# A change to a kernel

A Trainium2 kernel in Tile. Each change is traced through the code before it is run; then its result is given, and at the end why.

## The reference

~~~python
import numpy as np
import jax
import jax.numpy as jnp
def _softmax(x, axis=-1):
    return jax.nn.softmax(x, axis=axis)
def _gelu(x):
    return jax.nn.gelu(x, approximate=True)
def _silu(x):
    return jax.nn.silu(x)
def _sigmoid(x):
    return jax.nn.sigmoid(x)
def _layernorm(x, axis=-1, eps=1e-05):
    m = jnp.mean(x, axis=axis, keepdims=True)
    v = jnp.var(x, axis=axis, keepdims=True)
    return (x - m) / jnp.sqrt(v + eps)
def _scatter_add(tgt, idx, src, axis=0):
    return tgt.at[idx].add(src)
def _segment_sum(src, seg, n):
    return jax.ops.segment_sum(src, seg, n)
kernel_name = 'mk_gnn_preln_d1_gnn_r8_e49cb8'
def setup_inputs(seed: int=0):
    np.random.seed(seed)
    _w = jnp.asarray
    def _rec_inputs():
        import jax
        import jax.numpy as jnp
        _gk = jax.random.key(seed)
        x = -0.0003713 + 1 * jax.random.normal(jax.random.fold_in(_gk, 1), (6250, 256), jnp.float32)
        src = jax.random.randint(jax.random.fold_in(_gk, 2), (100000,), 0, 6250, jnp.int32)
        dst = jax.random.randint(jax.random.fold_in(_gk, 3), (100000,), 0, 6250, jnp.int32)
        _o = jnp.argsort(dst, stable=True)
        src = src[_o]
        dst = dst[_o]
        return (x, src, dst)
    x, src, dst = _rec_inputs()
    def _L0_gnn_setup():
        import jax, jax.numpy as jnp
        import numpy as np
        N = 6250
        E = 100000
        C = 256
        NOUT = 64
        NL = 4
        def _glorot(key, shape):
            fan_in, fan_out = (shape[-2], shape[-1])
            lim = np.sqrt(6.0 / (fan_in + fan_out)).astype(np.float32)
            return jax.random.uniform(key, shape, jnp.float32, -lim, lim)
        key = jax.random.key(seed)
        ks = jax.random.split(key, 16)
        inp = {'x': jax.random.normal(ks[0], (N, C), jnp.float32), 'src': jax.random.randint(ks[1], (E,), 0, N, jnp.int32), 'dst': jax.random.randint(ks[2], (E,), 0, N, jnp.int32), 'W1s': _glorot(ks[3], (NL - 1, C, C)), 'b1s': jax.random.normal(ks[4], (NL - 1, C), jnp.float32) * 0.01, 'W2s': _glorot(ks[5], (NL - 1, C, C)), 'b2s': jax.random.normal(ks[6], (NL - 1, C), jnp.float32) * 0.01, 'W3s': _glorot(ks[7], (NL - 1, C, C)), 'b3s': jax.random.normal(ks[8], (NL - 1, C), jnp.float32) * 0.01, 'cW1': _glorot(ks[9], (C, C)), 'cb1': jax.random.normal(ks[10], (C,), jnp.float32) * 0.01, 'cW2': _glorot(ks[11], (C, NOUT)), 'cb2': jax.random.normal(ks[12], (NOUT,), jnp.float32) * 0.01, 'cW3': _glorot(ks[13], (NOUT, C)), 'cb3': jax.random.normal(ks[14], (C,), jnp.float32) * 0.01}
        return inp
    _L0_gnn_all = _L0_gnn_setup()
    _L0_gnn_in = {k: v for k, v in _L0_gnn_all.items() if k in ('W1s', 'b1s', 'W2s', 'b2s', 'W3s', 'b3s', 'cW1', 'cb1', 'cW2', 'cb2', 'cW3', 'cb3')}
    del _L0_gnn_all
    return {'x': x, 'src': src, 'dst': dst, 'L0_gnn_W1s': _L0_gnn_in['W1s'], 'L0_gnn_b1s': _L0_gnn_in['b1s'], 'L0_gnn_W2s': _L0_gnn_in['W2s'], 'L0_gnn_b2s': _L0_gnn_in['b2s'], 'L0_gnn_W3s': _L0_gnn_in['W3s'], 'L0_gnn_b3s': _L0_gnn_in['b3s'], 'L0_gnn_cW1': _L0_gnn_in['cW1'], 'L0_gnn_cb1': _L0_gnn_in['cb1'], 'L0_gnn_cW2': _L0_gnn_in['cW2'], 'L0_gnn_cb2': _L0_gnn_in['cb2'], 'L0_gnn_cW3': _L0_gnn_in['cW3'], 'L0_gnn_cb3': _L0_gnn_in['cb3']}
def reference(x, src, dst, L0_gnn_W1s, L0_gnn_b1s, L0_gnn_W2s, L0_gnn_b2s, L0_gnn_W3s, L0_gnn_b3s, L0_gnn_cW1, L0_gnn_cb1, L0_gnn_cW2, L0_gnn_cb2, L0_gnn_cW3, L0_gnn_cb3):
    import jax
    import jax.numpy as jnp
    def _L0_gnn_ref(x, src, dst, W1s, b1s, W2s, b2s, W3s, b3s, cW1, cb1, cW2, cb2, cW3, cb3):
        import jax, jax.numpy as jnp
        import numpy as np
        N = 6250
        E = 100000
        C = 256
        NOUT = 64
        NL = 4
        def _glorot(key, shape):
            fan_in, fan_out = (shape[-2], shape[-1])
            lim = np.sqrt(6.0 / (fan_in + fan_out)).astype(np.float32)
            return jax.random.uniform(key, shape, jnp.float32, -lim, lim)
        def agg(h):
            return jax.ops.segment_sum(h[src], dst, num_segments=N)
        for l in range(NL - 1):
            h = x + agg(x)
            h = jax.nn.relu(h @ W1s[l] + b1s[l])
            h = jax.nn.relu(h @ W2s[l] + b2s[l])
            x = h @ W3s[l] + b3s[l]
        h = x + agg(x)
        h = jax.nn.relu(h @ cW1 + cb1)
        h = jax.nn.relu(h @ cW2 + cb2)
        return h @ cW3 + cb3
    h = jnp.maximum(_layernorm(x, axis=-1), 0.0)
    x = x + _L0_gnn_ref(h, src, dst, L0_gnn_W1s, L0_gnn_b1s, L0_gnn_W2s, L0_gnn_b2s, L0_gnn_W3s, L0_gnn_b3s, L0_gnn_cW1, L0_gnn_cb1, L0_gnn_cW2, L0_gnn_cb2, L0_gnn_cW3, L0_gnn_cb3)
    return x
_drawn_inputs = setup_inputs
def setup_inputs(seed=0):
    import zlib
    import numpy as np
    out = dict(_drawn_inputs(seed))
    spreads = {}
    factors = {'x': 36.531,
     'L0_gnn_b1s': 64.0,
     'L0_gnn_b2s': 39.015,
     'L0_gnn_b3s': 29.823,
     'L0_gnn_cb1': 200.0,
     'L0_gnn_cb2': 200.0,
     'L0_gnn_cb3': 200.0}
    for name, (base, spread) in spreads.items():
        noise = np.random.default_rng([zlib.crc32(name.encode()), seed]).standard_normal(out[name].shape)
        drawn = base * np.exp(spread * noise) if base else spread * noise
        out[name] = jnp.asarray(drawn.astype(out[name].dtype))
    for name, factor in factors.items():
        out[name] = (out[name] * factor).astype(out[name].dtype)
    return out
~~~

## The kernel

This version passes the check below.

~~~python
from contextlib import ExitStack
import concourse.bass as bass
import concourse.tile as tile
from concourse import mybir
from concourse.masks import make_identity
from concourse._compat import with_exitstack
F32 = mybir.dt.float32
I32 = mybir.dt.int32
U8 = mybir.dt.uint8
AF = mybir.ActivationFunctionType
OP = mybir.AluOpType
PSUM = bass.MemoryType.PSUM
DRAM = bass.MemoryType.DRAM
P = 128
@with_exitstack
def kernel_body(
    ctx: ExitStack,
    tc: tile.TileContext,
    x: bass.AP,
    src: bass.AP,
    dst: bass.AP,
    W1s: bass.AP,
    b1s: bass.AP,
    W2s: bass.AP,
    b2s: bass.AP,
    W3s: bass.AP,
    b3s: bass.AP,
    cW1: bass.AP,
    cb1: bass.AP,
    cW2: bass.AP,
    cb2: bass.AP,
    cW3: bass.AP,
    cb3: bass.AP,
    out: bass.AP,
):
    nc = tc.nc
    N, C = x.shape
    (E,) = src.shape
    NLAYER = W1s.shape[0]
    NOUT = cW2.shape[1]
    EPS = 1e-5
    KC = C // P
    NT = -(-N // P)
    LAST = N - (NT - 1) * P
    EC = -(-E // P)
    NB = NT + 1
    NTILE = (E + NT * (P - 1)) // P
    GR = 16
    NSLOT = -(-(NTILE + 1) // GR) * GR
    AHEAD = 8
    GN = 4
    groups = [(t, min(GN, NT - t)) for t in range(0, NT, GN)]
    const = ctx.enter_context(tc.tile_pool(name="const", bufs=1))
    dram = ctx.enter_context(tc.tile_pool(name="dram", bufs=1, space=DRAM))
    ident = const.tile([P, P], F32, name="ident")
    make_identity(nc, ident)
    iota_lo = const.tile([P, P], F32, name="iota_lo")
    nc.gpsimd.iota(iota_lo, pattern=[[1, P]], base=0, channel_multiplier=0,
                   allow_small_or_imprecise_dtypes=True)
    eps = const.tile([P, 1], F32, name="eps")
    nc.vector.memset(eps, EPS)
    zrow = const.tile([1, C], F32, name="zrow")
    nc.vector.memset(zrow, 0.0)
    acc = const.tile([P, NT * C], F32, name="acc")
    idx = const.tile([P, NSLOT], I32, name="idx")
    lo = const.tile([P, NSLOT], F32, name="lo")
    off = const.tile([1, NSLOT], I32, name="off")
    slots = dram.tile([P * NSLOT, 1], I32, name="slots")
    tables = [dram.tile([N + 1, C], F32, name=f"table{l}") for l in range(NLAYER + 1)]
    for tb in tables:
        nc.scalar.dma_start(out=tb[N:N + 1, :], in_=zrow)
    def rows_io(ap, t0, n, sb, load):
        whole = n if t0 + n < NT or LAST == P else n - 1
        if whole:
            d = ap[t0 * P:(t0 + whole) * P, :].rearrange("(t p) c -> p t c", p=P)
            s = sb[:, :whole, :]
            nc.sync.dma_start(out=s if load else d, in_=d if load else s)
        if whole < n:
            d = ap[(t0 + whole) * P:N, :]
            s = sb[:LAST, whole, :]
            nc.sync.dma_start(out=s if load else d, in_=d if load else s)
    def load_x(pool, t0, n):
        xt = pool.tile([P, GN, C], F32, name="xt", bufs=3)
        if t0 + n == NT and LAST < P:
            nc.vector.memset(xt[:, n - 1, :], 0.0)
        rows_io(x, t0, n, xt, True)
        return xt
    acc3 = acc.rearrange("p (t c) -> p t c", c=C)
    def norm_relu(pool):
        for t0, n in groups:
            xt = load_x(pool, t0, n)
            for i in range(n):
                stats = pool.tile([P, nc.vector.BN_STATS_DIM], F32, name="stats")
                nc.vector.bn_stats(stats, xt[:, i, :])
                mv = pool.tile([P, nc.vector.BN_AGGR_DIM], F32, name="mv")
                nc.vector.bn_aggr(mv, stats)
                std = pool.tile([P, 1], F32, name="std")
                nc.scalar.activation(std, mv[:, 1:2], AF.Sqrt, bias=eps)
                rstd = pool.tile([P, 1], F32, name="rstd")
                nc.vector.reciprocal(rstd, std)
                h = pool.tile([P, C], F32, name="h")
                nc.vector.tensor_scalar(h, xt[:, i, :], mv[:, 0:1], rstd[:, 0:1],
                                        op0=OP.subtract, op1=OP.mult)
                nc.scalar.activation(acc3[:, t0 + i, :], h, AF.Relu)
            rows_io(tables[0], t0, n, acc3[:, t0:t0 + n, :], False)
    with tc.tile_pool(name="prep", bufs=1) as prep, tc.tile_pool(
        name="norm", bufs=2
    ) as norm, tc.tile_pool(
        name="prep_ps", bufs=2, space=PSUM
    ) as pps, tc.tile_pool(name="prep_ps1", bufs=1, space=PSUM) as pps1:
        fill = prep.tile([P, NSLOT], I32, name="fill")
        nc.vector.memset(fill, N * P)
        nc.sync.dma_start(
            out=slots.rearrange("(p t) one -> p (t one)", p=P), in_=fill
        )
        full, rest = divmod(E, EC)
        dst_i = prep.tile([P, EC], I32, name="dst_i")
        nc.vector.memset(dst_i, NT * P)
        src_i = prep.tile([P, EC], I32, name="src_i")
        nc.vector.memset(src_i, N)
        for a, e in ((dst_i, dst), (src_i, src)):
            nc.sync.dma_start(
                out=a[:full, :], in_=e[0:full * EC].rearrange("(p c) -> p c", c=EC)
            )
            if rest:
                nc.sync.dma_start(
                    out=a[full:full + 1, :rest],
                    in_=e[full * EC:E].rearrange("(p c) -> p c", p=1),
                )
        hi_i = prep.tile([P, EC], I32, name="hi_i")
        nc.vector.tensor_scalar(hi_i, dst_i, 7, None, op0=OP.arith_shift_right)
        hi = prep.tile([P, EC], F32, name="hi")
        nc.vector.tensor_copy(hi, hi_i)
        lo_i = prep.tile([P, EC], I32, name="lo_i")
        nc.vector.tensor_scalar(lo_i, dst_i, P - 1, None, op0=OP.bitwise_and)
        packed = prep.tile([P, EC], I32, name="packed")
        nc.vector.tensor_scalar(packed, src_i, 7, None, op0=OP.logical_shift_left)
        nc.vector.tensor_tensor(packed, packed, lo_i, OP.bitwise_or)
        ones = prep.tile([P, P], F32, name="ones")
        nc.vector.memset(ones, 1.0)
        ones_row = prep.tile([P, EC], F32, name="ones_row")
        nc.vector.memset(ones_row, 1.0)
        before_i = prep.tile([P, P], I32, name="before_i")
        nc.gpsimd.iota(before_i, pattern=[[1, P]], base=0, channel_multiplier=-1)
        before = prep.tile([P, P], F32, name="before")
        nc.vector.tensor_scalar(before, before_i, 0.0, None, op0=OP.is_gt)
        iota_t = prep.tile([P, NSLOT], F32, name="iota_t")
        nc.gpsimd.iota(iota_t, pattern=[[1, NSLOT]], base=0, channel_multiplier=0,
                       allow_small_or_imprecise_dtypes=True)
        eq = prep.tile([P, NB, EC], U8, name="eq")
        cnt = prep.tile([P, NB], F32, name="cnt")
        for b in range(NB):
            nc.vector.tensor_scalar(eq[:, b, :], hi, float(b), None, op0=OP.is_equal,
                                    op1=OP.add, accum_out=cnt[:, b:b + 1])
        tot = pps1.tile([P, NB], F32, name="tot")
        nc.tensor.matmul(tot, ones, cnt, start=True, stop=True)
        tiles_i = prep.tile([P, NB], I32, name="tiles_i")
        nc.vector.tensor_scalar(tiles_i, tot, float(P - 1), None, op0=OP.add)
        nc.vector.tensor_scalar(tiles_i, tiles_i, 7, None, op0=OP.arith_shift_right)
        tiles = prep.tile([P, NB], F32, name="tiles")
        nc.vector.tensor_copy(tiles, tiles_i)
        ends = prep.tile([P, NB], F32, name="ends")
        nc.vector.tensor_tensor_scan(ends, ones_row[:, :NB], tiles, 0.0, op0=OP.mult, op1=OP.add)
        base = prep.tile([P, NB], F32, name="base")
        nc.vector.tensor_sub(base, ends, tiles)
        nc.vector.tensor_scalar(base, base, float(P), -1.0, op0=OP.mult, op1=OP.add)
        prior = pps1.tile([P, NB], F32, name="prior")
        nc.tensor.matmul(prior, before, cnt, start=True, stop=True)
        nc.vector.tensor_add(base, base, prior)
        tot_t = pps1.tile([P, 1], F32, name="tot_t")
        nc.tensor.matmul(tot_t[:NB], cnt, ones[:, :1], start=True, stop=True)
        tt_i = prep.tile([P, 1], I32, name="tt_i")
        nc.vector.tensor_scalar(tt_i[:NB], tot_t[:NB], float(P - 1), None, op0=OP.add)
        nc.vector.tensor_scalar(tt_i[:NB], tt_i[:NB], 7, None, op0=OP.arith_shift_right)
        tt = prep.tile([P, 1], F32, name="tt")
        nc.vector.tensor_copy(tt[:NB], tt_i[:NB])
        start_t = pps1.tile([P, 1], F32, name="tot_t")
        nc.tensor.matmul(start_t[:NB], before[:NB, :NB], tt[:NB], start=True, stop=True)
        first = prep.tile([P, 1], F32, name="first")
        nc.vector.tensor_copy(first[:NB], start_t[:NB])
        begun = prep.tile([P, NSLOT], F32, name="begun")
        nc.vector.tensor_scalar(begun[:NT], iota_t[:NT], first[:NT, 0:1], None, op0=OP.is_ge)
        for s in range(0, NSLOT, 512):
            w = min(512, NSLOT - s)
            row = pps1.tile([1, 512], F32, name="row")
            nc.tensor.matmul(row[:, :w], ones[:NT, :1], begun[:NT, s:s + w], start=True, stop=True)
            nc.vector.tensor_scalar(off[:, s:s + w], row[:, :w], -1.0, float(C),
                                    op0=OP.add, op1=OP.mult)
        rank = prep.tile([P, EC], F32, name="rank")
        nc.vector.memset(rank, 0.0)
        for b in range(NB):
            run = pps.tile([P, EC], F32, name="run")
            nc.vector.tensor_tensor_scan(run, ones_row, eq[:, b, :], base[:, b:b + 1],
                                         op0=OP.mult, op1=OP.add)
            nc.vector.copy_predicated(rank, eq[:, b, :], run)
        slot = prep.tile([P, EC], I32, name="slot")
        nc.vector.tensor_copy(slot, rank)
        lane = prep.tile([P, EC], I32, name="lane")
        nc.vector.tensor_scalar(lane, slot, P - 1, None, op0=OP.bitwise_and)
        nc.vector.tensor_scalar(slot, slot, 7, None, op0=OP.arith_shift_right)
        addr = prep.tile([P, EC], I32, name="addr")
        nc.vector.scalar_tensor_tensor(addr, lane, float(NSLOT), slot, op0=OP.mult, op1=OP.add)
        scatters = []
        for c in range(EC):
            st = nc.gpsimd.indirect_dma_start(
                out=slots[:, :],
                out_offset=bass.IndirectOffsetOnAxis(ap=addr[:, c:c + 1], axis=0),
                in_=packed[:, c:c + 1],
                in_offset=None,
            )
            tc.declare_no_dep(st.ins, group="scatter", reason="each edge has a slot of its own")
            tc.add_to_no_dep_group("scatter", st.ins)
            scatters.append(st.ins)
        norm_relu(norm)
        held = prep.tile([P, NSLOT], I32, name="held")
        ld = nc.sync.dma_start(out=held, in_=slots.rearrange("(p t) one -> p (t one)", p=P))
        for st in scatters:
            tc.add_manual_dep(
                ld.ins, st.name,
                mybir.DependencyInfo(mybir.DependencyClass.Sync, mybir.DependencyReason.DATA),
                reason="the scatters don't wait for each other",
            )
        nc.vector.tensor_scalar(idx, held, 7, None, op0=OP.arith_shift_right)
        held_lo = prep.tile([P, NSLOT], I32, name="held_lo")
        nc.vector.tensor_scalar(held_lo, held, P - 1, None, op0=OP.bitwise_and)
        nc.vector.tensor_copy(lo, held_lo)
    wpool = ctx.enter_context(tc.tile_pool(name="weights", bufs=1))
    def load_w(name, ap):
        k = ap.shape[0] // P
        w = wpool.tile([P, k, ap.shape[1]], F32, name=name)
        nc.scalar.dma_start(out=w, in_=ap.rearrange("(k p) n -> p k n", p=P))
        return w
    def load_b(name, ap):
        n = ap.shape[0]
        p = min(n, P)
        t = wpool.tile([p, n // p], F32, name=name)
        with nc.allow_non_contiguous_dma(reason="a bias, by partition"):
            nc.scalar.dma_start(out=t, in_=ap.rearrange("(k p) -> p k", p=p))
        return t
    def load_bcast(name, ap):
        t = wpool.tile([P, C], F32, name=name)
        nc.scalar.dma_start(out=t, in_=bass.AP(tensor=ap.tensor, offset=ap.offset,
                                               ap=[[0, P], [1, C]]))
        return t
    layers = []
    for l in range(NLAYER):
        layers.append((
            load_w(f"w1_{l}", W1s[l]), load_b(f"b1_{l}", b1s[l]),
            load_w(f"w2_{l}", W2s[l]), load_b(f"b2_{l}", b2s[l]),
            load_w(f"w3_{l}", W3s[l]), load_bcast(f"b3_{l}", b3s[l]),
        ))
    cw3 = wpool.tile([NOUT, C], F32, name="cw3")
    nc.scalar.dma_start(out=cw3, in_=cW3)
    head = (load_w("cw1", cW1), load_b("cb1", cb1), load_w("cw2", cW2), load_b("cb2", cb2),
            cw3, load_bcast("cb3", cb3))
    work = ctx.enter_context(tc.tile_pool(name="work", bufs=2))
    gath = ctx.enter_context(tc.tile_pool(name="gath", bufs=24))
    hots = ctx.enter_context(tc.tile_pool(name="hots", bufs=AHEAD + 4))
    ps_e = ctx.enter_context(tc.tile_pool(name="ps_e", bufs=3, space=PSUM))
    ps_m = ctx.enter_context(tc.tile_pool(name="ps_m", bufs=5, space=PSUM))
    def aggregate(table):
        rows, hot, at = {}, {}, {}
        def ready(j):
            rows[j] = gath.tile([P, C], F32, name="rows")
            nc.gpsimd.indirect_dma_start(
                out=rows[j], out_offset=None, in_=table[:, :],
                in_offset=bass.IndirectOffsetOnAxis(ap=idx[:, j:j + 1], axis=0),
            )
            hot[j] = hots.tile([P, P], F32, name="hot")
            nc.vector.tensor_scalar(hot[j], iota_lo, lo[:, j:j + 1], None, op0=OP.is_equal)
        with tc.manual_schedule(engines={mybir.EngineType.DVE}):
            for j in range(AHEAD):
                ready(j)
            for j in range(NTILE):
                if j % GR == 0:
                    _, at = nc.values_load_multi_w_load_instructions(
                        off[0:1, j:j + GR], engines=[mybir.EngineType.DVE],
                        min_val=0, max_val=(NT - 1) * C,
                    )
                if j + AHEAD < NTILE:
                    ready(j + AHEAD)
                sums = ps_e.tile([P, C], F32, name="sums")
                nc.tensor.matmul(sums, hot.pop(j), rows.pop(j), start=True, stop=True)
                dest = acc[:, bass.ds(at[j % GR], C)]
                nc.vector.tensor_tensor(dest, dest, sums, OP.add)
    def dense(hin, k, w, b, m, width, name):
        mc = -(-m // P)
        mp = min(m, P)
        ht = work.tile([P, KC, GN * P], F32, name=name)
        for i in range(mc):
            ps = ps_m.tile([P, GN * P], F32, name="ps")
            for c in range(k):
                nc.tensor.matmul(ps[:mp, :width], w[:, c, i * P:i * P + mp], hin[:, c, :width],
                                 start=(c == 0), stop=(c == k - 1))
            nc.scalar.activation(ht[:mp, i, :width], ps[:mp, :width], AF.Relu, bias=b[:mp, i:i + 1])
        return ht
    def mlp(weights, mid, table):
        w1, b1, w2, b2, w3, b3 = weights
        for t0, n in groups:
            width = n * P
            ht = work.tile([P, KC, GN * P], F32, name="ht")
            for c in range(KC):
                ps = ps_m.tile([P, GN * P], F32, name="ps")
                for i in range(n):
                    nc.tensor.transpose(ps[:, i * P:(i + 1) * P],
                                        acc3[:, t0 + i, c * P:(c + 1) * P], ident)
                nc.vector.tensor_copy(ht[:, c, :width], ps[:, :width])
            h1 = dense(ht, KC, w1, b1, C, width, "h1")
            h2 = dense(h1, KC, w2, b2, mid, width, "h2")
            if table is None:
                xt = load_x(work, t0, n)
                nc.gpsimd.tensor_tensor(xt[:, :n, :], xt[:, :n, :],
                                        b3[:, None, :].to_broadcast([P, n, C]), OP.add)
                o = work.tile([P, GN, C], F32, name="o")
            for i in range(0, n, 2):
                m = min(2, n - i)
                ps = ps_m.tile([P, 2, C], F32, name="ps")
                for q in range(m):
                    cols = slice((i + q) * P, (i + q + 1) * P)
                    if table is None:
                        nc.tensor.matmul(ps[:, q, :], h2[:mid, 0, cols], w3, start=True, stop=True)
                    else:
                        for c in range(KC):
                            nc.tensor.matmul(ps[:, q, :], h2[:, c, cols], w3[:, c, :],
                                             start=(c == 0), stop=(c == KC - 1))
                if table is None:
                    nc.vector.tensor_tensor(o[:, i:i + m, :], ps[:, :m, :], xt[:, i:i + m, :], OP.add)
                else:
                    nc.vector.tensor_tensor(acc3[:, t0 + i:t0 + i + m, :], ps[:, :m, :],
                                            b3[:, None, :].to_broadcast([P, m, C]), OP.add)
            if table is None:
                rows_io(out, t0, n, o, False)
            else:
                rows_io(table, t0, n, acc3[:, t0:t0 + n, :], False)
    for l in range(NLAYER):
        aggregate(tables[l])
        mlp(layers[l], C, tables[l + 1])
    aggregate(tables[NLAYER])
    mlp(head, NOUT, None)
_INS = ['x', 'src', 'dst', 'L0_gnn_W1s', 'L0_gnn_b1s', 'L0_gnn_W2s', 'L0_gnn_b2s', 'L0_gnn_W3s',
        'L0_gnn_b3s', 'L0_gnn_cW1', 'L0_gnn_cb1', 'L0_gnn_cW2', 'L0_gnn_cb2', 'L0_gnn_cW3',
        'L0_gnn_cb3']
_OUT = ((6250, 256), 'float32')
def kernel(**inputs):
    import numpy as _np
    import concourse.bacc as _bacc
    from concourse.bass_utils import run_bass_kernel_spmd as _run
    nc = _bacc.Bacc("TRN2", target_bir_lowering=False, num_devices=1)
    arrays, args = {}, []
    for name in _INS:
        a = _np.ascontiguousarray(inputs[name])
        arrays[f"in_{name}_dram"] = a
        args.append(nc.dram_tensor(f"in_{name}_dram", a.shape, mybir.dt.from_np(a.dtype), kind="ExternalInput").ap())
    shape, dtype = _OUT
    args.append(nc.dram_tensor("out_0_dram", shape, mybir.dt.from_np(_np.dtype(dtype)), kind="ExternalOutput").ap())
    with tile.TileContext(nc) as tc:
        kernel_body(tc, *args)
    r = _run(nc, [arrays], core_ids=[0])
    return r.results[0]["out_0_dram"]
~~~

## The check

Each version is built for the chip and then run in the instruction-level simulator with its race detector on. The run must end, and the outputs must be finite and agree with the reference within bounds. A version can fail by a data race, a semaphore race, a deadlock, NaN or inf, wrong values, a read of memory that it has not written, or a refusal by the build. The simulator fills memory that was never written with NaN and refuses most reads of bytes that still belong to an earlier tile. Tile gives a tile its slot at its first write; tiles of one tag take their slots in the order in which the code first writes them, while other ready work may be reordered; a deadlock over slots is found when the kernel is built. The race detector takes semaphore waits and drains, with what follows from them, as order. Queue order serves between TensorE's matmuls and transposes, except in the row-tile case below; on another engine it does not order a compute instruction's write after an earlier compute instruction's read, whatever the distance. It also counts as data races, when nothing orders them, two engines on one PSUM bank and 32-partition quadrant, reads included; two matmuls from different row tiles of one tiling mode into one bank and quadrant; and two Pool instructions in which different Q7 cores both read or both write the same 16 partitions, the cores being counted from each operand's start partition. A wait on an engine's compute instruction covers its earlier compute instructions. Most reads of SBUF or PSUM bytes last written under another tensor's name are refused, padding included.

## Change 1, to the kernel above

~~~diff
--- before.py
+++ after.py
@@ -7,13 +7,14 @@
 F32 = mybir.dt.float32
 I32 = mybir.dt.int32
 U8 = mybir.dt.uint8
+F32R = mybir.dt.float32r
 AF = mybir.ActivationFunctionType
 OP = mybir.AluOpType
 PSUM = bass.MemoryType.PSUM
 DRAM = bass.MemoryType.DRAM
 P = 128
 @with_exitstack
-def kernel_body(
+def any_edges(
     ctx: ExitStack,
     tc: tile.TileContext,
     x: bass.AP,
@@ -337,6 +338,403 @@
         mlp(layers[l], C, tables[l + 1])
     aggregate(tables[NLAYER])
     mlp(head, NOUT, None)
+@with_exitstack
+def sorted_edges(
+    ctx: ExitStack,
+    tc: tile.TileContext,
+    starts: bass.AP,
+    bases: bass.AP,
+    T: int,
+    x: bass.AP,
+    src: bass.AP,
+    dst: bass.AP,
+    W1s: bass.AP,
+    b1s: bass.AP,
+    W2s: bass.AP,
+    b2s: bass.AP,
+    W3s: bass.AP,
+    b3s: bass.AP,
+    cW1: bass.AP,
+    cb1: bass.AP,
+    cW2: bass.AP,
+    cb2: bass.AP,
+    cW3: bass.AP,
+    cb3: bass.AP,
+    out: bass.AP,
+):
+    nc = tc.nc
+    N, C = x.shape
+    (E,) = src.shape
+    NLAYER = W1s.shape[0]
+    NOUT = cW2.shape[1]
+    EPS = 1e-5
+    KC = C // P
+    NT = -(-N // P)
+    LAST = N - (NT - 1) * P
+    GN = 4
+    groups = [(t, min(GN, NT - t)) for t in range(0, NT, GN)]
+    NQ = starts.shape[1]
+    PW = NT // NQ * T
+    const = ctx.enter_context(tc.tile_pool(name="const", bufs=1))
+    dram = ctx.enter_context(tc.tile_pool(name="dram", bufs=1, space=DRAM))
+    work = ctx.enter_context(tc.tile_pool(name="work", bufs=2))
+    gath = ctx.enter_context(tc.tile_pool(name="gath", bufs=16))
+    ps_e = ctx.enter_context(tc.tile_pool(name="ps_e", bufs=2, space=PSUM))
+    ps_t = ctx.enter_context(tc.tile_pool(name="ps_t", bufs=2, space=PSUM))
+    ps_m = ctx.enter_context(tc.tile_pool(name="ps_m", bufs=3, space=PSUM))
+    ident = const.tile([P, P], F32, name="ident")
+    make_identity(nc, ident)
+    cols = const.tile([P, P], F32, name="cols")
+    nc.gpsimd.iota(cols, pattern=[[1, P]], base=0, channel_multiplier=0,
+                   allow_small_or_imprecise_dtypes=True)
+    eps = const.tile([P, 1], F32, name="eps")
+    nc.vector.memset(eps, EPS)
+    acc = const.tile([P, NT, C], F32, name="acc")
+    idx = const.tile([P, NT * T], I32, name="idx")
+    rel = const.tile([P, NT * T], F32, name="rel")
+    tables = [dram.tile([N, C], F32, name=f"table{l}") for l in range(NLAYER + 1)]
+    def rows_io(ap, t0, n, sb, load):
+        whole = n if t0 + n < NT or LAST == P else n - 1
+        if whole:
+            d = ap[t0 * P:(t0 + whole) * P, :].rearrange("(t p) c -> p t c", p=P)
+            s = sb[:, :whole, :]
+            nc.sync.dma_start(out=s if load else d, in_=d if load else s)
+        if whole < n:
+            d = ap[(t0 + whole) * P:N, :]
+            s = sb[:LAST, whole, :]
+            nc.sync.dma_start(out=s if load else d, in_=d if load else s)
+    def load_x(t0, n):
+        xt = work.tile([P, GN, C], F32, name="xt", bufs=3)
+        if t0 + n == NT and LAST < P:
+            nc.vector.memset(xt[:, n - 1, :], 0.0)
+        rows_io(x, t0, n, xt, True)
+        return xt
+    def windows():
+        wd = work.tile([P, NQ, P], I32, name="wd", bufs=1)
+        ws = work.tile([P, NQ, P], I32, name="ws", bufs=1)
+        for q in range(NQ):
+            for w, e in ((wd, dst), (ws, src)):
+                nc.gpsimd.indirect_dma_start(
+                    out=w[:PW, q, :], out_offset=None, in_=e.rearrange("(o e) -> o e", o=1),
+                    in_offset=bass.IndirectOffsetOnAxis(ap=starts[:PW, q:q + 1], axis=1),
+                )
+        fd = work.tile([P, NQ, P], F32, name="fd", bufs=1)
+        fs = work.tile([P, NQ, P], F32, name="fs", bufs=1)
+        for q in range(NQ):
+            nc.vector.tensor_copy(fd[:PW, q, :], wd[:PW, q, :])
+            nc.vector.tensor_scalar(fd[:PW, q, :], fd[:PW, q, :], bases[:PW, q:q + 1], None,
+                                    op0=OP.subtract)
+            nc.vector.tensor_copy(fs[:PW, q, :], ws[:PW, q, :])
+        for f, o in ((fd, rel), (fs, idx)):
+            for q0 in range(0, NQ, 4):
+                n = min(4, NQ - q0)
+                ps = ps_t.tile([P, 512], F32, name="pt")
+                for q in range(n):
+                    nc.tensor.transpose(ps[:, q * PW:(q + 1) * PW], f[:PW, q0 + q, :],
+                                        ident[:PW, :PW])
+                nc.vector.tensor_copy(o[:, q0 * PW:(q0 + n) * PW], ps[:, :n * PW])
+    def norm_relu():
+        for t0, n in groups:
+            xt = load_x(t0, n)
+            mv = work.tile([P, GN, nc.vector.BN_AGGR_DIM], F32, name="mv")
+            for i in range(n):
+                stats = work.tile([P, nc.vector.BN_STATS_DIM], F32, name="stats")
+                nc.vector.bn_stats(stats, xt[:, i, :])
+                nc.vector.bn_aggr(mv[:, i, :], stats)
+            std = work.tile([P, GN], F32, name="std")
+            nc.scalar.activation(std[:, :n], mv[:, :n, 1], AF.Sqrt, bias=eps)
+            rstd = work.tile([P, GN], F32, name="rstd")
+            nc.vector.reciprocal(rstd[:, :n], std[:, :n])
+            for i in range(n):
+                h = work.tile([P, C], F32, name="h", bufs=4)
+                nc.vector.tensor_scalar(h, xt[:, i, :], mv[:, i, 0:1], rstd[:, i:i + 1],
+                                        op0=OP.subtract, op1=OP.mult)
+                nc.scalar.activation(acc[:, t0 + i, :], h, AF.Relu)
+            rows_io(tables[0], t0, n, acc[:, t0:t0 + n, :], False)
+    def load_w(name, ap, pool=const, **kw):
+        k = ap.shape[0] // P
+        w = pool.tile([P, k, ap.shape[1]], F32, name=name, **kw)
+        nc.scalar.dma_start(out=w, in_=ap.rearrange("(k p) n -> p k n", p=P))
+        return w
+    def load_b(name, ap, pool=const, **kw):
+        n = ap.shape[0]
+        p = min(n, P)
+        t = pool.tile([p, n // p], F32, name=name, **kw)
+        with nc.allow_non_contiguous_dma(reason="a bias, by partition"):
+            nc.scalar.dma_start(out=t, in_=ap.rearrange("(k p) -> p k", p=p))
+        return t
+    def fused(name, w3_ap, b3_ap, w1_ap):
+        w3 = load_w("w3", w3_ap, work)
+        w1 = load_w("w1n", w1_ap, work)
+        b3 = load_b("b3", b3_ap, work)
+        w3t = work.tile([P, KC, C], F32, name="w3t")
+        for k in range(KC):
+            ps = ps_t.tile([P, 512], F32, name="pt")
+            for i in range(KC):
+                nc.tensor.transpose(ps[:, i * P:(i + 1) * P], w3[:, i, k * P:(k + 1) * P], ident)
+            nc.vector.tensor_copy(w3t[:, k, :], ps[:, :C])
+        b3b = work.tile([P, KC, P], F32, name="b3b")
+        nc.vector.tensor_copy(b3b, b3[:, :, None].to_broadcast([P, KC, P]))
+        w = const.tile([P, KC, C], F32, name=f"w31_{name}")
+        row = const.tile([P, C], F32, name=f"row_{name}")
+        for i in range(KC + 1):
+            ps = ps_t.tile([P, 512], F32, name="pt")
+            for k in range(KC):
+                left = w3t[:, k, i * P:(i + 1) * P] if i < KC else b3b[:, k, :]
+                nc.tensor.matmul(ps[:, :C], left, w1[:, k, :], start=(k == 0), stop=(k == KC - 1))
+            nc.vector.tensor_copy(w[:, i, :] if i < KC else row, ps[:, :C])
+        return w, row
+    def dense(hin, k, w, b, m, width, name):
+        mc = -(-m // P)
+        mp = min(m, P)
+        ht = work.tile([P, KC, GN * P], F32, name=name)
+        for i in range(mc):
+            ps = ps_m.tile([P, GN * P], F32, name="ps")
+            for c in range(k):
+                nc.tensor.matmul(ps[:mp, :width], w[:, c, i * P:i * P + mp], hin[:, c, :width],
+                                 start=(c == 0), stop=(c == k - 1))
+            nc.scalar.activation(ht[:mp, i, :width], ps[:mp, :width], AF.Relu, bias=b[:mp, i:i + 1])
+        return ht
+    def sum_tiles(b, table, sums, after):
+        for k in range(0, T, 2):
+            j = b * T + k
+            rows = gath.tile([P, 2, C], F32, name="rows")
+            for q in range(2):
+                nc.gpsimd.indirect_dma_start(
+                    out=rows[:, q, :], out_offset=None, in_=table[:, :],
+                    in_offset=bass.IndirectOffsetOnAxis(ap=idx[:, j + q:j + q + 1], axis=0),
+                )
+            hot = work.tile([P, 2, P], F32R, name="hot", bufs=4)
+            nc.vector.tensor_tensor(hot, cols[:, None, :].to_broadcast([P, 2, P]),
+                                    rel[:, j:j + 2, None].to_broadcast([P, 2, P]), OP.is_equal)
+            hi = work.tile([P, 2, C], F32R, name="hi", bufs=4)
+            nc.scalar.copy(hi, rows)
+            lo = work.tile([P, 2, C], F32R, name="lo", bufs=4)
+            nc.vector.tensor_tensor(lo, rows, hi, OP.subtract)
+            for q in range(2):
+                for part in (hi, lo):
+                    nc.tensor.matmul(sums, hot[:, q, :], part[:, q, :],
+                                     start=(k + q == 0 and part is hi),
+                                     stop=(k + q == T - 1 and part is lo))
+            if k == 2:
+                after()
+    def layer(l, table, nxt, w1, b1, w2, b2, mid, w3, row):
+        waiting = []
+        def after():
+            while waiting:
+                waiting.pop(0)()
+        def rest(t0, n, pt):
+            width = n * P
+            h1 = work.tile([P, KC, GN * P], F32, name="h1")
+            for c in range(KC):
+                if w1 is None:
+                    nc.scalar.activation(h1[:, c, :width], pt[c][:, :width], AF.Relu,
+                                         bias=b1[:, c:c + 1])
+                else:
+                    nc.scalar.copy(h1[:, c, :width], pt[c][:, :width])
+            if w1 is not None:
+                h1 = dense(h1, KC, w1, b1, C, width, "h1b")
+            h2 = dense(h1, KC, w2, b2, mid, width, "h2")
+            if nxt is None:
+                xt = load_x(t0, n)
+                nc.vector.tensor_tensor(xt[:, :n, :], xt[:, :n, :],
+                                        row[:, None, :].to_broadcast([P, n, C]), OP.add)
+                o = work.tile([P, GN, C], F32, name="o")
+            for i in range(0, n, 2):
+                m = min(2, n - i)
+                ps = ps_m.tile([P, 2, C], F32, name="ps")
+                for q in range(m):
+                    at = slice((i + q) * P, (i + q + 1) * P)
+                    if nxt is None:
+                        nc.tensor.matmul(ps[:, q, :], h2[:mid, 0, at], w3, start=True, stop=True)
+                    else:
+                        for c in range(KC):
+                            nc.tensor.matmul(ps[:, q, :], h2[:, c, at], w3[:, c, :],
+                                             start=(c == 0), stop=(c == KC - 1))
+                if nxt is None:
+                    nc.vector.tensor_tensor(o[:, i:i + m, :], ps[:, :m, :], xt[:, i:i + m, :], OP.add)
+                else:
+                    nc.vector.tensor_tensor(acc[:, t0 + i:t0 + i + m, :], ps[:, :m, :],
+                                            row[:, None, :].to_broadcast([P, m, C]), OP.add)
+            if nxt is None:
+                rows_io(out, t0, n, o, False)
+            else:
+                rows_io(nxt, t0, n, acc[:, t0:t0 + n, :], False)
+        def own(b, i, sums, pt):
+            u = work.tile([P, C], F32, name="u")
+            nc.vector.tensor_tensor(u, sums, acc[:, b, :], OP.add)
+            for c in range(KC):
+                nc.tensor.transpose(pt[c][:, i * P:(i + 1) * P], u[:, c * P:(c + 1) * P], ident)
+        for t0, n in groups:
+            pt = [ps_t.tile([P, GN * P], F32, name="pt") for _ in range(KC)]
+            for i in range(n):
+                sums = ps_e.tile([P, C], F32, name="sums")
+                sum_tiles(t0 + i, table, sums, after)
+                waiting.append(lambda b=t0 + i, i=i, sums=sums, pt=pt: own(b, i, sums, pt))
+            waiting.append(lambda t0=t0, n=n, pt=pt: rest(t0, n, pt))
+        after()
+    with tc.manual_schedule():
+        windows()
+        norm_relu()
+        w1 = load_w("w1_0", W1s[0])
+        b1 = [load_b(f"b1_{l}", b1s[l]) for l in range(NLAYER)] + [load_b("cb1", cb1)]
+        w2 = [load_w(f"w2_{l}", W2s[l]) for l in range(NLAYER)] + [load_w("cw2", cW2)]
+        b2 = [load_b(f"b2_{l}", b2s[l]) for l in range(NLAYER)] + [load_b("cb2", cb2)]
+        w3 = [fused(f"{l}", W3s[l], b3s[l], W1s[l + 1] if l + 1 < NLAYER else cW1)
+              for l in range(NLAYER)]
+        cw3 = const.tile([NOUT, C], F32, name="cw3")
+        nc.scalar.dma_start(out=cw3, in_=cW3)
+        cb3r = const.tile([P, C], F32, name="cb3r")
+        nc.scalar.dma_start(out=cb3r, in_=bass.AP(tensor=cb3.tensor, offset=cb3.offset,
+                                                  ap=[[0, P], [1, C]]))
+        for l in range(NLAYER):
+            layer(l, tables[l], tables[l + 1], w1 if l == 0 else None, b1[l], w2[l], b2[l], C,
+                  *w3[l])
+        layer(NLAYER, tables[NLAYER], None, None, b1[NLAYER], w2[NLAYER], b2[NLAYER], NOUT,
+              cw3, cb3r)
+@with_exitstack
+def kernel_body(
+    ctx: ExitStack,
+    tc: tile.TileContext,
+    x: bass.AP,
+    src: bass.AP,
+    dst: bass.AP,
+    W1s: bass.AP,
+    b1s: bass.AP,
+    W2s: bass.AP,
+    b2s: bass.AP,
+    W3s: bass.AP,
+    b3s: bass.AP,
+    cW1: bass.AP,
+    cb1: bass.AP,
+    cW2: bass.AP,
+    cb2: bass.AP,
+    cW3: bass.AP,
+    cb3: bass.AP,
+    out: bass.AP,
+):
+    nc = tc.nc
+    N, C = x.shape
+    (E,) = src.shape
+    NT = -(-N // P)
+    T = 18
+    NQ = 7
+    BQ = NT // NQ
+    PW = BQ * T
+    EC = -(-E // P)
+    EB = -(-E // P)
+    assert NT == NQ * BQ and PW <= P and NT < P
+    keep = ctx.enter_context(tc.tile_pool(name="keep", bufs=1))
+    starts = keep.tile([P, NQ], I32, name="starts")
+    bases = keep.tile([P, NQ], F32, name="bases")
+    good = keep.tile([1, 1], I32, name="good")
+    with tc.tile_pool(name="look", bufs=1) as look, tc.tile_pool(
+        name="look_ps", bufs=1, space=PSUM
+    ) as pps:
+        FAR = 1 << 20
+        run = look.tile([P, EC + 1], I32, name="run")
+        nc.vector.memset(run, FAR)
+        firsts_i = look.tile([1, EB], I32, name="firsts_i")
+        with nc.allow_non_contiguous_dma(reason="each tile's first destination"):
+            nc.sync.dma_start(out=firsts_i, in_=bass.AP(tensor=dst.tensor, offset=dst.offset,
+                                                        ap=[[0, 1], [P, EB]]))
+        full = (E - 1) // EC
+        nc.sync.dma_start(out=run[:full, :], in_=bass.AP(tensor=dst.tensor, offset=dst.offset,
+                                                         ap=[[EC, full], [1, EC + 1]]))
+        nc.sync.dma_start(out=run[full:full + 1, :E - full * EC],
+                          in_=dst[full * EC:E].rearrange("(o e) -> o e", o=1))
+        ident = look.tile([P, P], F32, name="ident")
+        make_identity(nc, ident)
+        ones = look.tile([P, P], F32, name="ones")
+        nc.vector.memset(ones, 1.0)
+        firsts = look.tile([1, EB], F32, name="firsts")
+        nc.vector.tensor_copy(firsts, firsts_i)
+        low_i = look.tile([P, 1], I32, name="low_i")
+        nc.gpsimd.iota(low_i, pattern=[[0, 1]], base=0, channel_multiplier=P)
+        low = look.tile([P, 1], F32, name="low")
+        nc.vector.tensor_copy(low, low_i)
+        NS = NT + 1
+        half = look.tile([P, 2], F32, name="half")
+        junk = look.tile([P, EB], F32, name="junk")
+        for h in range(2):
+            e0, e1 = h * (EB // 2), EB // 2 if h == 0 else EB
+            ps = pps.tile([P, 512], F32, name=f"ps{h}")
+            nc.tensor.matmul(ps[:NS, :e1 - e0], ones[0:1, :NS], firsts[:, e0:e1],
+                             start=True, stop=True)
+            nc.vector.tensor_scalar(junk[:NS, e0:e1], ps[:NS, :e1 - e0], low[:NS, 0:1], None,
+                                    op0=OP.is_lt, op1=OP.add, accum_out=half[:NS, h:h + 1])
+        at = look.tile([P, 1], F32, name="at")
+        nc.vector.tensor_tensor(at[:NS], half[:NS, 0:1], half[:NS, 1:2], OP.add)
+        nc.vector.tensor_scalar(at[:NS], at[:NS], -1.0, float(P), op0=OP.add, op1=OP.mult)
+        nc.vector.tensor_scalar(at[:NS], at[:NS], 0.0, float(E - P), op0=OP.max, op1=OP.min)
+        at_i = look.tile([P, 1], I32, name="at_i")
+        nc.vector.tensor_copy(at_i[:NS], at[:NS])
+        near_i = look.tile([P, P], I32, name="near_i")
+        nc.gpsimd.indirect_dma_start(
+            out=near_i[:NS, :], out_offset=None, in_=dst.rearrange("(o e) -> o e", o=1),
+            in_offset=bass.IndirectOffsetOnAxis(ap=at_i[:NS, 0:1], axis=1),
+        )
+        near = look.tile([P, P], F32, name="near")
+        nc.vector.tensor_copy(near[:NS], near_i[:NS])
+        less = look.tile([P, 1], F32, name="less")
+        nc.vector.tensor_scalar(junk[:NS, :P], near[:NS], low[:NS, 0:1], None,
+                                op0=OP.is_lt, op1=OP.add, accum_out=less[:NS])
+        nc.vector.tensor_tensor(at[:NS], at[:NS], less[:NS], OP.add)
+        wrong = look.tile([P, 2], F32, name="wrong")
+        nc.vector.memset(wrong, 0.0)
+        runf = look.tile([P, EC + 1], F32, name="runf")
+        nc.vector.tensor_copy(runf, run)
+        down = look.tile([P, EC], F32, name="down")
+        nc.vector.tensor_tensor(down, runf[:, 1:EC + 1], runf[:, :EC], OP.is_lt)
+        nc.vector.tensor_reduce(wrong[:, 0:1], down, axis=mybir.AxisListType.X, op=OP.max)
+        step = look.tile([P, NT], F32, name="step")
+        nc.vector.tensor_tensor(step[:NS], ident[:NS, 1:NS], ident[:NS, :NT], OP.subtract)
+        size = pps.tile([P, 1], F32, name="size")
+        nc.tensor.matmul(size[:NT], step[:NS, :], at[:NS], start=True, stop=True)
+        nc.vector.tensor_scalar(wrong[:NT, 1:2], size[:NT], float(T * P), None, op0=OP.is_gt)
+        bad = pps.tile([1, 2], F32, name="bad")
+        nc.tensor.matmul(bad, ones[:, 0:1], wrong, start=True, stop=True)
+        total = look.tile([1, 1], F32, name="total")
+        nc.vector.tensor_reduce(total, bad, axis=mybir.AxisListType.X, op=OP.add)
+        nc.vector.tensor_scalar(good, total, 0.0, None, op0=OP.is_equal)
+        sel_i = look.tile([P, PW], I32, name="sel_i")
+        nc.gpsimd.iota(sel_i, pattern=[[1, PW]], base=0, channel_multiplier=-T)
+        col_i = look.tile([P, NQ], I32, name="col_i")
+        nc.gpsimd.iota(col_i, pattern=[[-BQ, NQ]], base=0, channel_multiplier=1)
+        sel = look.tile([P, NQ, PW], F32, name="sel")
+        own = look.tile([P, NQ], F32, name="own")
+        own2 = look.tile([P, NQ], F32, name="own2")
+        nc.vector.tensor_scalar(own, col_i, 0.0, None, op0=OP.is_ge)
+        nc.vector.tensor_scalar(own2, col_i, float(BQ - 1), None, op0=OP.is_le)
+        nc.vector.tensor_tensor(own, own, own2, OP.mult)
+        some = look.tile([P, PW], F32, name="some")
+        ps = pps.tile([P, 2, NQ], F32, name="spread")
+        both = look.tile([P, 2, NQ], F32, name="both")
+        for q in range(NQ):
+            lo_p = -q * BQ * T
+            nc.vector.tensor_scalar(sel[:, q, :], sel_i, float(lo_p), None, op0=OP.is_ge)
+            nc.vector.tensor_scalar(some, sel_i, float(lo_p + T - 1), None, op0=OP.is_le)
+            nc.vector.tensor_tensor(sel[:, q, :], sel[:, q, :], some, OP.mult)
+            nc.vector.tensor_tensor(both[:NT, 0, q:q + 1], own[:NT, q:q + 1], at[:NT], OP.mult)
+            nc.vector.tensor_tensor(both[:NT, 1, q:q + 1], own[:NT, q:q + 1], low[:NT], OP.mult)
+            nc.tensor.matmul(ps[:PW, :, q], sel[:NT, q, :], both[:NT, :, q], start=True, stop=True)
+        spread = look.tile([P, 2, NQ], F32, name="spread_s")
+        nc.vector.tensor_copy(spread[:PW], ps[:PW])
+        nc.vector.tensor_copy(bases[:PW], spread[:PW, 1, :])
+        part_i = look.tile([P, NQ], I32, name="part_i")
+        nc.gpsimd.iota(part_i, pattern=[[BQ * P * T, NQ]], base=0, channel_multiplier=P)
+        part = look.tile([P, NQ], F32, name="part")
+        nc.vector.tensor_copy(part, part_i)
+        nc.vector.scalar_tensor_tensor(part[:PW], bases[:PW], float(-T), part[:PW],
+                                       op0=OP.mult, op1=OP.add)
+        nc.vector.tensor_tensor(part[:PW], part[:PW], spread[:PW, 0, :], OP.add)
+        nc.vector.tensor_scalar(starts[:PW], part[:PW], float(E - P), None, op0=OP.min)
+        sorted_ok = nc.values_load(good[0:1, 0:1], min_val=0, max_val=1)
+    rest = (x, src, dst, W1s, b1s, W2s, b2s, W3s, b3s, cW1, cb1, cW2, cb2, cW3, cb3, out)
+    with tc.If(sorted_ok == 1) as branch:
+        sorted_edges(tc, starts, bases, T, *rest)
+    with branch.Else():
+        any_edges(tc, *rest)
 _INS = ['x', 'src', 'dst', 'L0_gnn_W1s', 'L0_gnn_b1s', 'L0_gnn_W2s', 'L0_gnn_b2s', 'L0_gnn_W3s',
         'L0_gnn_b3s', 'L0_gnn_cW1', 'L0_gnn_cb1', 'L0_gnn_cW2', 'L0_gnn_cb2', 'L0_gnn_cW3',
         'L0_gnn_cb3']
~~~

### Trace

1. Inventory of the diff.
 - `F32R` is added, and the old body becomes `any_edges`, text unchanged.
 - `sorted_edges` is new: DRAM `table0..3`; SBUF pools `const`, `work`, `gath`; PSUM pools `ps_e` (2), `ps_t` (2), `ps_m` (3); helpers `windows`, `norm_relu`, `fused`, `sum_tiles`, `layer`.
 - The new `kernel_body` computes `starts`, `bases` and `good` from `dst` in pool `look`, with five PSUM tags in `look_ps`.
 - `tc.If(sorted_ok == 1)` picks `sorted_edges`, the Else picks `any_edges`.

2. Constants: N=6250, E=100000, NT=49, NQ=7, BQ=7, T=18, PW=126, EC=EB=782. The assert `NT == NQ * BQ and PW <= P and NT < P` holds.

3. Is every byte of `run` written? It is memset to FAR. full = 99999//782 = 127, and rows 0..126 read 783 elements each, the last reaching element 99314. Row 127 takes 100000-99314 = 686 elements and the rest stays FAR. All are written and in bounds. `firsts_i` reads up to 781*128 = 99968, also in bounds.

4. Does `at` hold block starts? `half` counts the tile firsts below 128*b, and `at` = (count-1)*128 clamped to [0, 99872]. `near` holds the 128 destinations from there, and `less` counts those below 128*b. Block 0: -128 is clamped to 0, less is 0, so at is 0. Row 49: 781*128 = 99968 is clamped to 99872, less is 128, so at is 100000. Correct at both ends.

5. Which branch runs? Inputs are sorted by `argsort(dst)`, so `down` is 0 everywhere. The mean block size is 2048 with a deviation near 45, and `float(T * P)` is 2304, more than five deviations above. `good` is therefore 1 and `sorted_edges` executes.

6. Do the `spread` matmuls break one another in one bank? Each has `start=True, stop=True` and its own two columns. A first matmul clears bits, not data, over its bank and quadrants (the Trainium skill's PSUM page), and nothing accumulates across q. All are TensorE writes from one tile position. Closed.

7. Values of `starts`. `part_i` = q*7*128*18 + 128*p. For p = 18*(b-7q)+k, `bases[:PW]` is 128*b. Subtracting 18*128*b leaves 128*k, and adding the spread `at` gives at[b]+128*k. Block 0, k=0 gives 0; block 20 at k=17 gives at[20]+2176. Then `nc.vector.tensor_scalar(starts[:PW], part[:PW], float(E - P), None, op0=OP.min)` caps at 99872. The gather stays in bounds, so no access leaves `dst` or `src`.

8. What do surplus windows contribute? For a middle block, the windows past its last edge hold later destinations, so `dst - bases` is at least 128 and `OP.is_equal` against `cols` (0..127) finds nothing. Edges of the preceding block before `at` are never read. Middle blocks are exact.

9. The last block, b=48: rows 6144..6249, 106 nodes, about 1696 edges, so at[48] is near 98304. k=12 starts at 99840 and reads to 99967. k=13 would start at 99968 but is capped to 99872; k=14..17 are capped to 99872 too. Does anything mask the repeated edges? `rel` is only `wd` minus `bases`, and `bases` is 6144 for all 18 windows. Edges 99872..99999 have destinations near 6242..6249, so rel is about 98..105, inside `cols`. `sum_tiles` runs `for k in range(0, T, 2)` over all 18 windows and accumulates each. With these numbers edges 99968..99999 are added five times and edges 99872..99967 more than five times. The count of capped windows moves with the random size, but 18 windows cover 2304 edges where about 1696 exist; several are capped for any plausible draw. No printed line compares `part` with `starts`. The sums of about eight nodes are wrong.

10. Size of that error: for those nodes the aggregate is several times its proper value in layer 0. Their table rows feed about 16 gathers each in layer 1, then more in layers 2 and 3, and the last block overcounts again in every layer. The outputs of those rows differ by multiples, and the error spreads through much of the graph, while remaining finite.

11. Does the space fit in `sorted_edges`? The total is near the limit, so in bytes with 32-byte padding.
 - const: 512+512+32+50176+3552+3552+2048+128+6656+128+6144+3072+1024+1024 = 78560.
 - work: index buffers 14336, xt 12288, four small stats tags 256, h 4096, w3/w1n/w3t 12288, b3 64, b3b 2048, h1/h1b/h2 24576, hot 4096, hi and lo 16384, o 8192, u 2048 = 100672.
 - gath: 16*2048 = 32768. keep: 96.
 - Total 212096 against about 212,800 (about 208 KiB). It fits by about 700 bytes. PSUM uses 2+2+3 = 7 banks; `look_ps` uses 5.

12. Slots under `manual_schedule`. `sums` has two slots: block b's is read by `own(b)` during block b+1 at k=2, before block b+2 writes. The two `pt` tiles of the next group are first written in `own`, queued after the previous `rest`, which reads the old ones. `hi`, `lo` and `hot` are made and consumed in one pass. No cycle shows.

13. Operand legality. `hot`, `hi`, `lo` are float32r for both matmul operands, written by VectorE and ScalarE into SBUF. `hi` plus `lo` reconstructs the row closely. The VectorE add `u` has one PSUM input and one SBUF input. The Pool instructions, iota and indirect DMAs among them, use no PSUM. `acc` rows of block b are read by `own` before that group's `rest` overwrites them. The padding rows of `xt` are memset. `wd[:PW]` is written before its reads. No earlier failure is found here.

14. Weighing: the build, ordering and initialization points close on the printed lines. The repeated last windows are certain for the given sorted input on every schedule: `OP.min` caps them and `rel` is not adjusted. The forecast is finite output that disagrees with the reference.

Verdict before the run: it gives wrong values (chance of passing: 5 in 100).

### Result

The version gave wrong values.

~~~text
output 0 (6250, 256): relative error 1.804e-01 (under 2e-2 is asked for); farthest at (6246, 8): 36528.40234375 for 6054.705078125
~~~

## Trying a fix

Step 9 found this fault: row 6246 lies in block 48, whose capped windows add edges from 99872 onwards again, hence 36528.40234375 for 6054.705078125. The repair must silence lanes before a window's uncapped start, while `part` still holds it. `near` is capped too, but `less` recounts there.

~~~diff
--- before.py
+++ after.py
@@ -345,4 +345,5 @@
     starts: bass.AP,
     bases: bass.AP,
+    skip: bass.AP,
     T: int,
     x: bass.AP,
@@ -423,4 +424,6 @@
         for q in range(NQ):
             nc.vector.tensor_copy(fd[:PW, q, :], wd[:PW, q, :])
+            nc.vector.scalar_tensor_tensor(fd[:PW, q, :], cols[:PW, :], skip[:PW, q:q + 1],
+                                           fd[:PW, q, :], op0=OP.is_ge, op1=OP.mult)
             nc.vector.tensor_scalar(fd[:PW, q, :], fd[:PW, q, :], bases[:PW, q:q + 1], None,
                                     op0=OP.subtract)
@@ -628,4 +631,5 @@
     starts = keep.tile([P, NQ], I32, name="starts")
     bases = keep.tile([P, NQ], F32, name="bases")
+    skip = keep.tile([P, NQ], F32, name="skip")
     good = keep.tile([1, 1], I32, name="good")
     with tc.tile_pool(name="look", bufs=1) as look, tc.tile_pool(
@@ -730,8 +734,10 @@
         nc.vector.tensor_tensor(part[:PW], part[:PW], spread[:PW, 0, :], OP.add)
         nc.vector.tensor_scalar(starts[:PW], part[:PW], float(E - P), None, op0=OP.min)
+        nc.vector.tensor_scalar(skip[:PW], part[:PW], float(E - P), 0.0,
+                                op0=OP.subtract, op1=OP.max)
         sorted_ok = nc.values_load(good[0:1, 0:1], min_val=0, max_val=1)
     rest = (x, src, dst, W1s, b1s, W2s, b2s, W3s, b3s, cW1, cb1, cW2, cb2, cW3, cb3, out)
     with tc.If(sorted_ok == 1) as branch:
-        sorted_edges(tc, starts, bases, T, *rest)
+        sorted_edges(tc, starts, bases, skip, T, *rest)
     with branch.Else():
         any_edges(tc, *rest)
~~~

`skip` is 0 for uncapped windows and 128 or more past the end. Skipped lanes get destination 0, which becomes -6144 after subtracting block 48's base and matches no column; block 0 starts at most at 2176 and is never capped. `skip` costs 32 bytes of the about 700 left. Residual risks are the per-partition scalar in `scalar_tensor_tensor` and a numerical fault so far hidden, both judged small. Chance of passing: 90 in 100.

The patched version passed the check.

The pass confirms that the repeated edges were the fault and that the wrong values hid no second one the check can see; the patched version was not run on a chip. The patch cures the fault: `starts` stays capped, and each edge of block 48 counts once. It gives up nothing of the change, and costs one `tile` of 32 bytes and a few VectorE instructions. `near` needs no mending, since `less` recounts from the clamped `at`.

## Why change 1 failed

The deciding rule comes from the code alone: each edge must enter its node's sum once, so a window slid back to stay in bounds has to drop the lanes that an earlier window covers. Before the change every edge had a slot of its own in `slots`, and unused slots pointed at the zero row N. A chip would be harmed too, because the same instructions add the same rows again.

The trace in hindsight. Step 9 decided it. Its counts rest on an estimated `at[48]` of 98304; under it k=13..17 give five copies of edges 99968..99999, and k=12 a sixth of 99872..99967, as stated. Steps 7 and 8 hold: the capped gather stays in bounds, and later destinations make surplus windows harmless for middle blocks, as step 8 says. Step 10's finite disagreement is what the run gave, though one farthest element does not show how far the error spread. That the patched version passes supports steps 11 to 13 for slots and operands, and the 32 bytes of `skip` fitted.

To carry over. When fixed-size windows over an array are clamped at its end to stay in bounds, check that every element the clamp re-reads still enters the result only once, by a mask or by other means, and do so by running the last block with real numbers.
